# A change to a kernel

A Trainium2 kernel in raw Bass. Each change is traced through the code before it is run; then its result is given, and at the end why.

## The inputs

From the reference program:

~~~python
kernel_name = 'mk_seq_postln_d1_jaxref_r8_3449e5'
~~~

The reference program's inputs, by name, type and shape:

~~~text
L0_attn_x: float32 [2, 1024, 256]
L0_attn_Wq: float32 [256, 256]
L0_attn_Wk: float32 [256, 64]
L0_attn_Wv: float32 [256, 64]
L0_attn_Wo: float32 [256, 256]
L0_ffn_router_w: float32 [8, 256]
L0_ffn_gate_up_proj: float32 [8, 256, 1024]
L0_ffn_down_proj: float32 [8, 512, 256]
L0_ffn_shared_gate_w: float32 [256, 512]
L0_ffn_shared_up_w: float32 [256, 512]
L0_ffn_shared_down_w: float32 [512, 256]
~~~

## The kernel

This version passes the check below. Parts that the changes do not touch are left out, as marked.

~~~python
import concourse.bass as bass
from concourse import mybir
from contextlib import ExitStack
F32 = mybir.dt.float32
BF16 = mybir.dt.bfloat16
I32 = mybir.dt.int32
ALU = mybir.AluOpType
ACT = mybir.ActivationFunctionType
AX = mybir.AxisListType
P = 128
B, T, C = 2, 1024, 256
NTOK = B * T
NH, NG, D = 16, 4, 16
HG = NH // NG
NU = B * NG
E, H, I = 8, 256, 512
KC = C // P
NT = NTOK // P
CH = 512
NCH = NTOK // CH
TPC = CH // P
FC = I // P
NQ = T // P
# ... lines 24 to 29 left out
SUBS = 32
TH = NQ * (P // SUBS - 1)
KROWS = TH0 + TH
assert KROWS <= P
SCALE = float(D) ** -0.5
EPS = 1e-5
MT = NTOK // P + E - 1
NZ = 4
VW = D + 1
VP = 32
STEP = 3
CF_ID, CF_SEL, CF_IOTA, CF_LE, CF_THR = 0, 128, 256, 264, 328
CF_J = CF_THR + NT
CF_TOK = CF_J + MT
CF_N = CF_TOK + NT
CB_ID, CB_MQK, CB_TRI, CB_ONE = 0, 128, 256, 384
# ... lines 46 to 57 left out
def prob_group(s):
    tiles = []
    for j in range(4):
        if s <= j:
            tiles.append((j, 0, j, s, s == 0, s == j))
        else:
            qi, i, at = NQ - 1 - j, s - j - 1, NQ - 2 - 2 * j
# ... lines 65 to 76 left out
A_TILES = row_max_tiles()
NA = len(A_TILES) + 1
HALF_A = min(t for t, tile in enumerate(A_TILES) if tile[0] >= NQ // 2)
GROUPS = 9
SB = 3
# ... lines 82 to 87 stand in the diff
        return u * NA + NA - 1 if last else (u + 1) * NA + LEAD - 1
    if isinstance(u, int) and u == 0:
        return t
    return u * NA + (t - 1 if t < LEAD else t)
def max_stream(u):
    own = [(u, t) for t in range(NA - 1)]
# ... lines 94 to 96 left out
def layer(nc, x_d, xT_d, wq_d, wk_d, wv_d, wo_d, rt_d, gu_d, dn_d, sg_d, su_d, sd_d, cf_d, cb_d, al_d, one_d, zero_d, thq_d, thk_d,
          out_d):
    with ExitStack() as ctx:
        def sb(name, shape, dt=F32):
# ... lines 101 to 109 left out
        ps = ctx.enter_context(nc.psum_tensor("ps", [P, 8, 512], F32))
        wgu = sb("wgu", [P, E * KC * 2 * I])
        qk_or_dn = sb("qk_or_dn", [P, E * FC * H])
        qk16 = qk_or_dn[:, :].bitcast(BF16)
        Q6 = [qk16[:, i * HG * T:(i + 1) * HG * T].rearrange("p (h t) -> p h t", h=HG) for i in range(STEP)]
        k_at = STEP * HG * T
        K6 = [qk16[:, k_at + i * T:k_at + (i + 1) * T] for i in range(STEP)]
        wdn = qk_or_dn
        wsg = sb("wsg", [P, KC, I])
        wsu = sb("wsu", [P, KC, I])
        wsd = sb("wsd", [P, FC, H])
        x_all = sb("x_all", [P, NT, C])
# ... lines 122 to 128 stand in the diff
        yU = sb("yU", [P, 2, 512])
        wq = yU[:, 0, :].rearrange("p (k n) -> p k n", k=KC)
        wkv = yU[:, 1, 0:KC * P].rearrange("p (k n) -> p k n", k=KC)
        wo = sb("wo", [P, KC, C])
        rt = sb("rt", [P, KC, E])
        cf = sb("cf", [P, CF_N])
        cb = sb("cb", [P, CB_N], BF16)
        tmp = sb("tmp", [P, 4096 + 2 * (C + 1)])
        wide16 = wgu[:, 0:DIRECT * 3 * CH].bitcast(BF16)
        wide = [wide16[:, n * 6 * CH:(n + 1) * 6 * CH].rearrange("p (s t) -> p s t", s=6) for n in range(DIRECT)]
        t16 = wgu[:, DIRECT * 3 * CH:DIRECT * 3 * CH + (NJ - DIRECT) * 3 * CH // 2].bitcast(BF16)
        parts0 = {n: t16[:, (n - DIRECT) * 3 * CH:(n - DIRECT + 1) * 3 * CH].rearrange("p (a t) -> p a t", a=3)
                  for n in range(DIRECT, NJ)}
        vT = tmp[NG * D:P, 3840:3840 + CH]
        rest0 = [tmp[:, 2304 + r * CH:2304 + (r + 1) * CH] for r in range(3)]
# ... lines 144 to 152 stand in the diff
        xs = [tmp[:, 4096 + i * (C + 1):4096 + (i + 1) * (C + 1)] for i in range(2)]
        xsT = [tmp[:, 3584 + i * 256:3584 + (i + 1) * 256].rearrange("p (k t) -> p k t", k=KC) for i in range(2)]
        z = [rows[:, i, 0:C] for i in range(NZ)]
# ... lines 156 to 162 left out
        mv = sb("mv", [P, NT, 2])
        rstd = sb("rstd", [P, NT])
        half = sb("half", [P, NT])
        lg = sb("lg", [P, NT, E])
        top = sb("top", [P, NT])
        eq = sb("eq", [P, NT, E])
        first = sb("first", [P, NT])
        oh = sb("oh", [P, NT, E])
        oh16 = sb("oh16", [P, NT, E], BF16)
        score = sb("score", [P, NT])
        many = sb("many", [P, E, NT])
        cnt = sb("cnt", [P, E])
        cum = sb("cum", [P, E, E])
        end = sb("end", [P, E])
        start = sb("start", [P, E])
        place = sb("place", [P, NT, E])
        slotf = sb("slotf", [P, NT])
        slot = sb("slot", [P, NT], I32)
        after = sb("after", [P, MT, E])
        etf = sb("etf", [P, MT])
        et = sb("et", [P, MT], I32)
        tok = sb("tok", [P, MT], I32)
        zst = [sb(f"zst{i}", [P, 6]) for i in range(NZ)]
        zmv = [sb(f"zmv{i}", [P, 2]) for i in range(NZ)]
        zrs = [sb(f"zrs{i}", [P, 1]) for i in range(NZ)]
        idf = cf[:, CF_ID:CF_ID + P]
# ... lines 189 to 194 stand in the diff
        ones = cb[:, CB_ONE:CB_ONE + P]
        s_wq, s_w0, s_x, s_wo, s_wsh, s_wgu, s_wdn = (
            sem(n) for n in ("s_wq", "s_w0", "s_x", "s_wo", "s_wsh", "s_wgu", "s_wdn"))
        s_xT = [sem(f"s_xT{i}") for i in range(NCH)]
# ... lines 199 to 208 left out
        s_st, s_exp, s_mask, s_pv, s_yev = (sem(n) for n in ("s_st", "s_exp", "s_mask", "s_pv", "s_yev"))
        s_yst = [sem(f"s_yst{i}") for i in range(2)]
        s_den, s_rd, s_rds = sem("s_den"), sem("s_rd"), sem("s_rds")
        s_ch = [sem(f"s_ch{i}") for i in range(NCH)]
        s_rb, s_yn, s_op, s_res, s_bn, s_rstd, s_x1, s_tp, s_x1T, s_lg = (
            sem(n) for n in ("s_rb", "s_yn", "s_op", "s_res", "s_bn", "s_rstd", "s_x1", "s_tp", "s_x1T", "s_lg"))
        s_half = sem("s_half")
        s_zero, s_zf = sem("s_zero"), sem("s_zf")
        s_rt, s_oh, s_rank, s_ez, s_score, s_slot, s_xsc = (
            sem(n) for n in ("s_rt", "s_oh", "s_rank", "s_ez", "s_score", "s_slot", "s_xsc"))
        s_sc = sem("s_sc")
        s_g, s_u, s_sg, s_h, s_dn, s_acc = (sem(n) for n in ("s_g", "s_u", "s_sg", "s_h", "s_dn", "s_acc"))
        s_xs = [sem(f"s_xs{i}") for i in range(2)]
        s_et, s_ete, s_eg, s_eu, s_es, s_eh, s_eht, s_ehe, s_ed = (
# ... lines 223 to 236 left out
        def _(sp):
# ... lines 238 to 267 left out
            def load_den(b):
                sp.dma_start(den[:, b * P:(b + 1) * P],
                             yT_d[:, :, D, b * NH:(b + 1) * NH, :].rearrange("a j h t -> (a j) h t")
                             ).then_inc(s_den, 16)
# ... lines 272 to 276 left out
            def load_yT(c):
                b, n = c // 2, D // KC
                for kc in range(KC):
                    for j in range(TPC):
                        sp.dma_start(yTc[c % 3][:, kc, j * P:(j + 1) * P],
                                     yT_d[c % 2, j, kc * n:(kc + 1) * n, b * NH:(b + 1) * NH, :]
                                     ).then_inc(s_ch[c], 16)
# ... lines 284 to 286 left out
            def step(u, k, last=False, more=True):
                if more:
                    sp.wait_ge(s_pv, u * GROUPS + 3)
                    load_unit(u + 2, (k + 2) % STEP)
                store_y(u, 0)
                if not last:
                    max_rows(u + 1, (k + 1) % STEP, u == NU - 2)
                store_y(u, 1)
# ... lines 295 to 344 left out
            for n in range(DIRECT, NJ):
# ... lines 346 to 352 left out
                sp.dma_start(dst[:, r:r + m, col:col + CH].rearrange("a r t -> r a t"),
                             parts0[n][0:m, :, :]).then_inc(s_pw, 16)
            max_rows(0, 0)
# ... lines 356 to 367 stand in the diff
            load_den(1)
# ... lines 369 to 380 stand in the diff
                sp.dma_start(xs[k], xs_d[bass.ds(j * P, P), :]).then_inc(s_xs[k], 16)
            acc_t = acc_d[0:NTOK, :].rearrange("(n p) c -> p n c", p=P)
            for c in range(NCH):
                v = slice(c * TPC, (c + 1) * TPC)
                if c == NCH - 1:
# ... lines 386 to 388 left out
                sp.wait_ge(s_acc, TPC * (c + 1))
                sp.dma_start(acc_t[:, v, :], x_all[:, v, :]).then_inc(s_accd, 16)
# ... lines 391 to 394 left out
            sp.wait_ge(s_accd, 16 * NCH)
            for i in range(NZ):
                sp.wait_ge(s_out[i], 16 * ((MT + NZ - 1 - i) // NZ))
        @block.tensor
        def _(pe):
            pe.wait_ge(s_wq, 16)
            def job(n):
# ... lines 402 to 407 left out
                for kc in range(KC):
                    w = wq[:, kc, k * P:(k + 1) * P] if k < 2 else wkv[:, kc, :]
                    mm = pe.matmul(ps[:, 4 + n % 4, :], w, xTc[:, c, kc, :], start=kc == 0, stop=kc == KC - 1)
                mm.then_inc(s_prj, 1)
            def values(c):
# ... lines 413 to 415 left out
                for t in range(TPC):
                    mm = pe.transpose(ps[:, 3, t * NG * D:(t + 1) * NG * D], vT[:, t * P:(t + 1) * P],
# ... lines 418 to 439 left out
            def score(u, s, p):
                k, i = u % STEP, u * (4 * GROUPS) + 4 * s + p
                _, _, qi, kb, _, _ = prob_group(s)[p]
                if s == 0 and p == 0:
                    pe.wait_ge(s_mrow, u * 48 + 48)
                    pe.wait_ge(s_vs, u + 1)
                pe.wait_ge(s_exp, i + 1)
                o = ps[:, 4 + i % SB, :]
                pe.matmul(o, K6[k][0:KROWS, kb * P:(kb + 1) * P], Q6[k][0:KROWS, :, qi * P:(qi + 1) * P],
                          start=True, stop=True).then_inc(s_st, 1)
            def weigh(u, s):
                pe.wait_ge(s_exp, u * (4 * GROUPS) + 4 * s + 4 + SB)
                if s <= 1:
                    pe.wait_ge(s_yev, u * 2 + s + 1)
                if s < GROUPS - 1:
                    pe.wait_ge(s_mask, u * (GROUPS - 1) + s + 1)
                for p, (j, bank, _, kb, begins, ends) in enumerate(prob_group(s)):
                    mm = pe.matmul(ps[32 * j:32 * j + VP, 2 + bank, :], Vs[:, u % STEP, kb, :],
                                   probs[:, 4 * (s % 3) + p, :], start=begins, stop=ends, skip_group_check=True)
                mm.then_inc(s_pv, 1)
# ... lines 460 to 470 left out
            def step(u):
                todo = max_stream(u + 1)[AHEAD:] if u + 1 < NU else []
                if u + 2 < NU:
                    todo += max_stream(u + 2)[:AHEAD]
                for s in range(1, GROUPS + 1):
                    at = 0
                    for c in ORDER[s - 1]:
                        if c == "M":
                            some(todo, 1)
                        elif c == "W":
                            weigh(u, s - 1)
                        elif s < GROUPS or u + 1 < NU:
                            score(u + s // GROUPS, s % GROUPS, at)
                            at += 1
                assert not todo
# ... lines 486 to 500 left out
                    first_max(n - 1)
            first_max(NJ - 1)
# ... lines 503 to 559 stand in the diff
                k = j % 2
                pe.wait_ge(s_xs[k], (j // 2 + 1) * 16)
                if j >= 1:
                    pe.wait_ge(s_ete, j)
# ... lines 564 to 609 stand in the diff
                e = experts[j] = pe.value_load(et[0:1, j:j + 1], min_val=0, max_val=E - 1)
                pe.wait_ge(s_ete, j + 1)
                if j >= 2:
                    pe.wait_ge(s_eh, j - 1)
                for half_i, done in ((0, s_eg), (1, s_eu)):
                    for kc in range(KC):
                        mm = pe.matmul(ps[:, 2 * k + half_i, :], xsT[k][:, kc, :],
                                       wgu[:, bass.ds(e * (KC * 2 * I) + (kc * 2 * I + half_i * I), I)],
                                       start=kc == 0, stop=kc == KC - 1)
                    mm.then_inc(done, 1)
            def hidden_T(j):
                k = j % 2
                pe.wait_ge(s_eh, j + 1)
                if j >= 2:
                    pe.wait_ge(s_ehe, j - 1)
                for f in range(FC):
                    mm = pe.transpose(ps[:, 4 + k, f * P:(f + 1) * P], eh[k][:, f * P:(f + 1) * P], idf)
                mm.then_inc(s_eht, 1)
            def expert_down(j):
# ... lines 629 to 631 left out
                for f in range(FC):
                    mm = pe.matmul(ps[:, 7, 0:H], ehT[j % 2][:, f, :],
                                   wdn[:, bass.ds(experts[j] * (FC * H) + f * H, H)],
                                   start=f == 0, stop=f == FC - 1)
                mm.then_inc(s_ed, 1)
            pe.wait_ge(s_wgu, 16 * E)
            pe.wait_ge(s_wdn, 16 * E)
# ... lines 639 to 648 left out
        def _(act):
            def put_values(c):
                act.wait_ge(s_vps, c + 1)
                b = c // 2
                for t in range(TPC):
                    kb = (c % 2) * TPC + t
                    ins = act.activation(V_all[:, b * NG:(b + 1) * NG, kb, 0:D],
# ... lines 656 to 658 left out
            for n in range(NJ):
# ... lines 660 to 669 left out
                else:
                    act.activation(parts0[n][0:m, 0, :], ps[0:m, 4 + n % 4, :], ACT.Copy).then_inc(s_ph, 1)
                if k == 2:
                    if c >= 1:
                        act.wait_ge(s_vps, c)
                    act.activation(vT, ps[NG * D:P, 4 + n % 4, :], ACT.Copy).then_inc(s_vT, 1)
                if n and JOBS[n - 1][1] == 2:
                    put_values(JOBS[n - 1][0])
                if n >= ACT_CASTS:
                    act.wait_ge(s_pr, n + 1)
                    act.activation(parts0[n][0:m, 1, :], rest0[n % 3][0:m, :], ACT.Copy).then_inc(s_pm, 1)
            def weights(u, s):
                for p in range(4):
                    act.wait_ge(s_st, u * (4 * GROUPS) + 4 * s + p + 1)
                    if p == 0:
# ... lines 685 to 693 stand in the diff
                        act.activation(yU[:, 0, :], ps[:, 2, :], ACT.Copy).then_inc(s_yev, 1)
                if not last:
                    weights(u + 1, 0)
                act.wait_ge(s_pv, u * GROUPS + GROUPS + 3)
                act.wait_ge(s_yst[1], u * 16 + 16)
                act.activation(yU[:, 1, :], ps[:, 3, :], ACT.Copy).then_inc(s_yev, 1)
# ... lines 700 to 716 stand in the diff
                if j >= 2:
                    act.wait_ge(s_eu, j - 1)
                act.activation(xsT[k].rearrange("p k t -> p (k t)"), ps[:, 6, 0:C], ACT.Copy).then_inc(s_ete, 1)
                act.activation(tok[:, j:j + 1], xs[k][:, C:C + 1], ACT.Copy).then_inc(s_tok, 1)
            def silu(j):
                k = j % 2
                act.wait_ge(s_eg, j + 1)
                if j >= 2:
                    act.wait_ge(s_eh, j - 1)
                act.activation(esG[k], ps[:, 2 * k, :], ACT.Silu).then_inc(s_es, 1)
            def hidden_T(j):
                k = j % 2
                act.wait_ge(s_eht, j + 1)
                if j >= 2:
                    act.wait_ge(s_ed, j - 1)
                act.activation(ehT[k].rearrange("p f t -> p (f t)"), ps[:, 4 + k, :], ACT.Copy).then_inc(s_ehe, 1)
# ... lines 733 to 735 left out
            for j in range(MT):
# ... lines 737 to 742 left out
        def _(dve):
# ... lines 744 to 772 left out
            dve.memset(credit[:, 2:3], 0.0).then_inc(s_yev, 2)
            dve.memset(credit[:, 3:4], 0.0).then_inc(s_yst[0], 16)
            dve.memset(credit[:, 4:5], 0.0).then_inc(s_yst[1], 16)
            def split_max(u):
                dve.wait_ge(s_amax, max_index(u, NA - 2) + 1)
# ... lines 778 to 780 left out
                dve.tensor_scalar(mparts[:, 0, :], m, -1.0, None, ALU.mult).then_inc(s_split, 1)
# ... lines 782 to 787 left out
                dve.tensor_tensor(mparts[:, 2, :], mrest[:], mparts[:, 1, :], ALU.subtract).then_inc(s_mparts, 1)
            def turned_max(u):
                dve.wait_ge(s_aps, max_index(u, NA - 1, u == NU - 1) + 1)
                if u > 0:
# ... lines 792 to 797 stand in the diff
                    if t == NA - 1:
                        turned_max(v)
                    else:
# ... lines 801 to 859 stand in the diff
                dve.wait_ge(s_u, n + 1)
                if f == 0 and c >= 2:
# ... lines 862 to 904 stand in the diff
                dve.wait_ge(s_eu, j + 1)
                if j >= 2:
                    dve.wait_ge(s_eht, j - 1)
                dve.tensor_tensor(eh[k], esG[k], ps[:, 2 * k + 1, :], ALU.mult).then_inc(s_eh, 1)
            def add_rows(j):
                k = j % NZ
                dve.wait_ge(s_ed, j + 1)
                dve.wait_ge(s_zin[k], (j // NZ + 1) * 16)
                dve.tensor_tensor(z[k], ps[:, 7, 0:H], z[k], ALU.add).then_inc(s_z, 1)
# ... lines 914 to 917 left out
            def finish(j):
# ... lines 919 to 921 left out
                dve.tensor_scalar(z[k], z[k], zmv[k][:, 0:1], zrs[k][:], ALU.subtract, ALU.mult).then_inc(s_fin, 1)
# ... lines 923 to 931 left out
        def _(pool):
# ... lines 933 to 969 left out
            def zero_slots():
                pool.wait_ge(s_zero, 1 + NZ)
                xs_t = xs_d.rearrange("(n p) c -> p n c", p=P)
                pool.dma_start(xs_t[:, 0:NT, :], rows[:]).then_inc(s_zf, 16)
                pool.dma_start(xs_t[:, NT:MT, :], rows[:, 0:MT - NT, :]).then_inc(s_zf, 16)
                pool.dma_start(acc_d[NTOK:NTOK + NZ, :], rows[0:NZ, 0, 0:C]).then_inc(s_zf, 16)
            zero = pool.to_reg(0.0)
            def mask_probs(u, s):
                pool.wait_ge(s_exp, u * (4 * GROUPS) + 4 * s + 1 + SB)
# ... lines 979 to 987 stand in the diff
                    if s == 3 and u == NU - 2:
                        zero_slots()
                    if s in (3, 5) and u == 0:
                        load_half_x(s // 5)
                    if s in (3, 5) and u == 1:
# ... lines 993 to 1013 stand in the diff
                                        None).then_inc(s_sc, 16)
            pool.wait_ge(s_sc, 16 * NT)
            pool.wait_ge(s_accd, 16 * NCH)
# ... lines 1017 to 1022 left out
            def spread_of(j):
                k = j % NZ
                pool.wait_ge(s_zmv, j + 1)
                pool.tensor_scalar(zrs[k][:], zmv[k][:, 1:2], EPS, None, ALU.add).then_inc(s_zrs, 1)
                pool.wait_ge(s_zrs, 2 * j + 1)
                pool.tensor_tensor(zrs[k][:], zrs[k][:], half[:, 0:1], ALU.pow).then_inc(s_zrs, 1)
# ... lines 1029 to 1041 left out
def constants():
    bf16 = mybir.dt.np(BF16)
    import numpy as np
    cf = np.zeros((P, CF_N), np.float32)
# ... lines 1046 to 1070 left out
    at = np.array([t for t in range(T) if t % P and t % SUBS == 0])
# ... lines 1072 to 1095 left out
~~~

## The check

Each version is built for the chip and then run in the instruction-level simulator with its race detector on. The run must end, and the outputs must be finite and agree with the reference within bounds. A version can fail by a data race, a semaphore race, a deadlock, NaN or inf, wrong values, a read of memory that it has not written, or a refusal by the build. The simulator fills memory that was never written with NaN and refuses most reads of bytes that still belong to an earlier tile. The race detector takes semaphore waits and drains, with what follows from them, as order. Queue order serves between TensorE's matmuls and transposes, except in the row-tile case below; on another engine it does not order a compute instruction's write after an earlier compute instruction's read, whatever the distance. It also counts as data races, when nothing orders them, two engines on one PSUM bank and 32-partition quadrant, reads included; two matmuls from different row tiles of one tiling mode into one bank and quadrant; and two Pool instructions in which different Q7 cores both read or both write the same 16 partitions, the cores being counted from each operand's start partition. A wait on an engine's compute instruction covers its earlier compute instructions. Most reads of SBUF or PSUM bytes last written under another tensor's name are refused, padding included.

## Change 1, to the kernel above

~~~diff
--- before.py
+++ after.py
@@ -82,6 +82,8 @@
 LEAD, AHEAD = 3, 15
 LONG, SHORT = "SMSMSMWMSM", "SMSMSMWMS"
 ORDER = (SHORT, LONG) * 4 + (SHORT,)
+ROUTE_OPS = 7
+LAST_ORDER = ("SSSWS", "SSSWS", "SRSSWRS", "SPSPSPWPS", "SPSPSPWPS", "SSSWS", "STSSWS", "SLSSWS", "W")
 assert NA % 2 == 0 and GROUPS % STEP == 0 and sum(o.count("M") for o in ORDER) == NA
 def max_index(u, t, last=False):
     if t == NA - 1:
@@ -122,7 +124,8 @@
         probs = sb("probs", [P, 3 * 4, 512])
         pr2 = probs[:, :, :].rearrange("p a b -> p (a b)")
         xTc = pr2[:, 0:NCH * KC * CH].rearrange("p (c k t) -> p c k t", c=NCH, k=KC)
-        x1T = pr2[:, 0:KC * NTOK].rearrange("p (k t) -> p k t", k=KC)
+        x1T = [qk_or_dn[:, 2 * KC * T:3 * KC * T].rearrange("p (k t) -> p k t", k=KC),
+               pr2[:, 0:KC * T].rearrange("p (k t) -> p k t", k=KC)]
         rows = sb("rows", [P, NT, C + 1])
         V_all = sb("V_all", [P, NU, NQ, VW])
         Vs = sb("Vs", [P, STEP, NQ, VP])
@@ -144,9 +147,9 @@
         yTc = [tmp[:, i * 1024:(i + 1) * 1024].rearrange("p (k t) -> p k t", k=KC) for i in range(3)]
         rdc = [tmp[0:NH, 3072 + i * CH:3072 + (i + 1) * CH] for i in range(2)]
         den = tmp[:, 4096:4096 + 256]
-        hT = tmp[:, 0:2048].rearrange("p (f t) -> p f t", f=FC)
-        hT0 = tmp[:, 3072:3584]
-        sG = [tmp[:, 2048 + i * 512:2048 + (i + 1) * 512] for i in range(2)]
+        hT = pr2[:, 2048:4096].rearrange("p (f t) -> p f t", f=FC)
+        sG = [pr2[:, 4096 + i * 512:4096 + (i + 1) * 512] for i in range(2)]
+        hT0 = pr2[:, 5120:5632]
         esG = [tmp[:, i * 512:(i + 1) * 512] for i in range(2)]
         eh = [tmp[:, 1024 + i * 512:1024 + (i + 1) * 512] for i in range(2)]
         ehT = [tmp[:, 2048 + i * 512:2048 + (i + 1) * 512].rearrange("p (f t) -> p f t", f=FC) for i in range(2)]
@@ -189,6 +192,15 @@
         sel = cf[0:NH, CF_SEL:CF_SEL + P]
         def hidden_part(c, f):
             return hT0 if f == 0 and c % 2 else hT[:, f, :]
+        def x1T_part(c):
+            return x1T[c // 2][:, :, (c % 2) * CH:(c % 2 + 1) * CH]
+        spread_bank = (0, 1, 6, 7)
+        turn_bank = ((1, 7), (1, 7), (6, 7), (6, 7))
+        logit_bank = (0, 6)
+        def project_bank(n):
+            return n % 2 if n >= NT // 2 else (7, 0)[n % 2]
+        def gate_bank(n):
+            return 2 if n % 2 else 4
         id16 = cb[:, CB_ID:CB_ID + P]
         mask_qk = cb[:, CB_MQK:CB_MQK + P]
         tri = cb[:, CB_TRI:CB_TRI + P]
@@ -356,12 +368,14 @@
             sp.wait_ge(s_kw, 64)
             sp.wait_ge(s_pw, 16 * (NJ - DIRECT))
             for u in range(NU):
+                if u == NU - 2:
+                    load_den(0)
+                    for c in range(2):
+                        load_yT(c)
                 step(u, u % STEP, last=u == NU - 1, more=u + 2 < NU)
                 if u == NU - 2:
-                    load_den(0)
                     store_rden(0)
                     for c in range(2):
-                        load_yT(c)
                         load_rden(c)
             for i in range(2):
                 sp.wait_ge(s_yst[i], 16 * (NU + 1))
@@ -369,12 +383,14 @@
             load_yT(2)
             store_rden(1)
             for c in range(2, NCH):
-                if c == 3:
-                    sp.wait_ge(s_op, TPC)
-                    load_yT(c)
                 sp.wait_ge(s_rb, c - 1)
                 load_rden(c)
-            for e in range(E):
+                if c == 2:
+                    sp.wait_ge(s_op, TPC)
+                    load_yT(3)
+            for e in (0, 1, 2, 3, 6, 7, 4, 5):
+                if e == 4:
+                    sp.wait_ge(s_u, 2 * FC)
                 sp.dma_start(wdn[:, e * FC * H:(e + 1) * FC * H].rearrange("p (f n) -> p f n", f=FC),
                              dn_d[e].rearrange("(f p) n -> p f n", p=P)).then_inc(s_wdn, 16)
             def load_tile(j, k):
@@ -503,57 +519,89 @@
             some(max_stream(1)[:AHEAD], AHEAD)
             for p in range(4):
                 score(0, 0, p)
-            for u in range(NU):
-                step(u)
             def spread(c):
                 pe.wait_ge(s_ch[c], 16 * (KC * TPC + 1))
                 if c >= 2:
-                    pe.wait_ge(s_yn, c - 1)
-                pe.matmul(ps[:, c % 2, :], sel, rdc[c % 2], start=True, stop=True).then_inc(s_rb, 1)
-            def project(c):
-                pe.wait_ge(s_yn, c + 1)
-                for t in range(TPC):
-                    n = c * TPC + t
-                    at = TPC - 1 - t if c % 2 else t
-                    if n >= 2:
-                        pe.wait_ge(s_res, n - 1)
-                    for kc in range(KC):
-                        mm = pe.matmul(ps[:, 2 + n % 2, 0:C], yTc[c % 3][:, kc, at * P:(at + 1) * P], wo[:, kc, :],
-                                       start=kc == 0, stop=kc == KC - 1)
-                    mm.then_inc(s_op, 1)
-            def route(c):
+                    pe.wait_ge(s_x1T, KC * 2)
+                pe.matmul(ps[:, spread_bank[c], :], sel, rdc[c % 2], start=True, stop=True).then_inc(s_rb, 1)
+            def project(n):
+                c, t = n // TPC, n % TPC
+                at = TPC - 1 - t if c % 2 else t
+                if t == 0:
+                    pe.wait_ge(s_yn, c + 1)
+                if n == NT // 2:
+                    pe.wait_ge(s_rt, 1)
+                if n >= 2:
+                    pe.wait_ge(s_res, n - 1)
+                for kc in range(KC):
+                    mm = pe.matmul(ps[:, project_bank(n), 0:C], yTc[c % 3][:, kc, at * P:(at + 1) * P], wo[:, kc, :],
+                                   start=kc == 0, stop=kc == KC - 1)
+                mm.then_inc(s_op, 1)
+            def turn(c):
                 pe.wait_ge(s_x1, c + 1)
                 if c >= 1:
                     pe.wait_ge(s_x1T, KC * c)
                 for kc in range(KC):
                     for t in range(TPC):
-                        mm = pe.transpose(ps[:, 4 + kc, t * P:(t + 1) * P],
+                        mm = pe.transpose(ps[:, turn_bank[c][kc], t * P:(t + 1) * P],
                                           x_all[:, c * TPC + t, kc * P:(kc + 1) * P], idf)
                     mm.then_inc(s_tp, 1)
-                pe.wait_ge(s_x1T, KC * (c + 1))
+            def logits(c):
+                pe.wait_ge(s_x1T, KC * (c + 1 if c < 2 else NCH))
                 for t in range(TPC):
-                    n = c * TPC + t
+                    at = (c % 2) * TPC + t
                     for kc in range(KC):
-                        mm = pe.matmul(ps[:, 6, n * E:(n + 1) * E], x1T[:, kc, n * P:(n + 1) * P], rt[:, kc, :],
+                        mm = pe.matmul(ps[:, logit_bank[c // 2], at * E:(at + 1) * E],
+                                       x1T[c // 2][:, kc, at * P:(at + 1) * P], rt[:, kc, :],
                                        start=kc == 0, stop=kc == KC - 1)
                 mm.then_inc(s_lg, 1)
+            def last_step():
+                u, spreads, projects = NU - 1, 0, 0
+                pe.wait_ge(s_wo, 32)
+                for s in range(1, GROUPS + 1):
+                    at = 0
+                    for c in LAST_ORDER[s - 1]:
+                        if c == "S":
+                            score(u, s, at)
+                            at += 1
+                        elif c == "W":
+                            weigh(u, s - 1)
+                        elif c == "R":
+                            spread(spreads)
+                            spreads += 1
+                        elif c == "P":
+                            project(projects)
+                            projects += 1
+                        elif c == "T":
+                            turn(0)
+                        else:
+                            logits(0)
+            for u in range(NU - 1):
+                step(u)
+            last_step()
             def gate_up(n):
                 c, f = n // FC, n % FC
+                if n == 0:
+                    pe.wait_ge(s_exp, SB + NU * 4 * GROUPS)
+                if n == 1:
+                    pe.wait_ge(s_yev, 2 * NU + 2)
                 if n >= 2:
                     pe.wait_ge(s_h, n - 1)
                 for w, bank, done in ((wsg, 0, s_g), (wsu, 1, s_u)):
                     for kc in range(KC):
-                        mm = pe.matmul(ps[:, bank + 2 * (n % 2), :], w[:, kc, f * P:(f + 1) * P],
-                                       x1T[:, kc, c * CH:(c + 1) * CH], start=kc == 0, stop=kc == KC - 1)
+                        mm = pe.matmul(ps[:, gate_bank(n) + bank, :], w[:, kc, f * P:(f + 1) * P],
+                                       x1T_part(c)[:, kc, :], start=kc == 0, stop=kc == KC - 1)
                     mm.then_inc(done, 1)
             def down(c):
                 pe.wait_ge(s_h, FC * (c + 1))
                 for t in range(TPC):
                     n = c * TPC + t
+                    if n == 0:
+                        pe.wait_ge(s_res, NT)
                     if n >= 2:
                         pe.wait_ge(s_acc, n - 1)
                     for f in range(FC):
-                        mm = pe.matmul(ps[:, 4 + n % 2, 0:H], hidden_part(c, f)[:, t * P:(t + 1) * P], wsd[:, f, :],
+                        mm = pe.matmul(ps[:, n % 2, 0:H], hidden_part(c, f)[:, t * P:(t + 1) * P], wsd[:, f, :],
                                        start=f == 0, stop=f == FC - 1)
                     mm.then_inc(s_dn, 1)
             def rows_T(j):
@@ -564,46 +612,47 @@
                 for kc in range(KC):
                     mm = pe.transpose(ps[:, 6, kc * P:(kc + 1) * P], xs[k][:, kc * P:(kc + 1) * P], idf)
                 mm.then_inc(s_et, 1)
-            pe.wait_ge(s_wo, 32)
-            pe.wait_ge(s_yev, 2 * NU + 2)
-            spread(0)
-            for c in range(NCH):
-                if c % 2 == 0:
-                    spread(c + 1)
-                project(c)
-                if c >= 1:
-                    route(c - 1)
-                if c == 1:
-                    spread(2)
+            def rank():
+                pe.wait_ge(s_oh, 2)
+                flat = oh16[:, :, :].rearrange("p n e -> p (n e)")
+                pe.matmul(ps[:, 7, 0:NT * E], tri, flat, start=True, stop=False, skip_group_check=True)
+                for n in range(NT - 1):
+                    later = ps[:, 7, (n + 1) * E:NT * E].rearrange("p (n e) -> p n e", e=E)
+                    pe.matmul(later, ones, oh16[:, n:n + 1, :].broadcast_to([P, NT - 1 - n, E]), start=False,
+                              stop=n == NT - 2, skip_group_check=True)
+                for n in range(NT):
+                    mm = pe.matmul(ps[:, 6, 256:256 + E], ones, oh16[:, n, :], start=n == 0, stop=n == NT - 1)
+                mm.then_inc(s_rank, 1)
             pe.wait_ge(s_wsh, 48)
             gate_up(0)
-            route(NCH - 1)
-            pe.wait_ge(s_res, NT)
+            turn(1)
             gate_up(1)
-            pe.wait_ge(s_oh, 1)
-            flat = oh16[:, :, :].rearrange("p n e -> p (n e)")
-            pe.matmul(ps[:, 7, 0:NT * E], tri, flat, start=True, stop=False, skip_group_check=True)
-            for n in range(NT - 1):
-                later = ps[:, 7, (n + 1) * E:NT * E].rearrange("p (n e) -> p n e", e=E)
-                pe.matmul(later, ones, oh16[:, n:n + 1, :].broadcast_to([P, NT - 1 - n, E]), start=False,
-                          stop=n == NT - 2, skip_group_check=True)
-            for n in range(NT):
-                mm = pe.matmul(ps[:, 6, 256:256 + E], ones, oh16[:, n, :], start=n == 0, stop=n == NT - 1)
-            mm.then_inc(s_rank, 1)
+            logits(1)
             gate_up(2)
             gate_up(3)
-            for c in range(NCH):
-                if c + 1 < NCH:
-                    gate_up(FC * (c + 1))
-                    gate_up(FC * (c + 1) + 1)
-                else:
+            spread(2)
+            spread(3)
+            for n in range(NT // 2, NT):
+                project(n)
+            down(0)
+            turn(2)
+            gate_up(4)
+            turn(3)
+            gate_up(5)
+            logits(2)
+            logits(3)
+            gate_up(6)
+            rank()
+            gate_up(7)
+            for c in range(1, NCH):
+                if c == NCH - 1:
                     pe.wait_ge(s_slot, 1)
                     rows_T(0)
                     rows_T(1)
                 down(c)
                 if c + 1 < NCH:
-                    gate_up(FC * (c + 1) + 2)
-                    gate_up(FC * (c + 1) + 3)
+                    for f in range(FC):
+                        gate_up(FC * (c + 1) + f)
             experts = {}
             def expert_up(j):
                 k = j % 2
@@ -685,9 +734,15 @@
                         act.wait_ge(s_pv, u * GROUPS + s + 1)
                     act.activation(probs[:, 4 * (s % 3) + p, :], ps[:, 4 + (4 * s + p) % SB, :], ACT.Exp, scale=SCALE
                                    ).then_inc(s_exp, 1)
+            def copy_turned(c):
+                for kc in range(KC):
+                    act.wait_ge(s_tp, KC * c + kc + 1)
+                    act.activation(x1T_part(c)[:, kc, :], ps[:, turn_bank[c][kc], :], ACT.Copy).then_inc(s_x1T, 1)
             def step(u, last=False):
                 for s in range(1, GROUPS):
                     weights(u, s)
+                    if last and s == GROUPS - 2:
+                        copy_turned(0)
                     if s == 4:
                         act.wait_ge(s_pv, u * GROUPS + 4 + 3)
                         act.wait_ge(s_yst[0], u * 16 + 16)
@@ -700,17 +755,23 @@
             weights(0, 0)
             for u in range(NU):
                 step(u, last=u == NU - 1)
-            for c in range(NCH):
-                for kc in range(KC):
-                    act.wait_ge(s_tp, KC * c + kc + 1)
-                    act.activation(x1T[:, kc, c * CH:(c + 1) * CH], ps[:, 4 + kc, :], ACT.Copy).then_inc(s_x1T, 1)
-            act.wait_ge(s_rt, 2)
-            act.activation(score[:], top[:], ACT.Exp, scale=-1.0).then_inc(s_ez, 1)
+            def odds(b):
+                v = slice(b * NT // 2, (b + 1) * NT // 2)
+                act.wait_ge(s_rt, ROUTE_OPS * b + 2)
+                act.activation(score[:, v], top[:, v], ACT.Exp, scale=-1.0).then_inc(s_ez, 1)
             for n in range(NCH * FC):
                 act.wait_ge(s_g, n + 1)
                 if n >= 2:
                     act.wait_ge(s_h, n - 1)
-                act.activation(sG[n % 2], ps[:, 2 * (n % 2), :], ACT.Silu).then_inc(s_sg, 1)
+                if n == 4:
+                    copy_turned(2)
+                if n == 5:
+                    copy_turned(3)
+                act.activation(sG[n % 2], ps[:, gate_bank(n), :], ACT.Silu).then_inc(s_sg, 1)
+                if n == 0:
+                    copy_turned(1)
+                if n in (1, 5):
+                    odds(n // 5)
             def rows_T(j):
                 k = j % 2
                 act.wait_ge(s_et, j + 1)
@@ -792,6 +853,9 @@
                     dve.wait_ge(s_mrow, u * 48)
                 dve.tensor_copy(mrow[:], ps[0:3 * HG * NQ, a_bank(u, NA - 1), 0:P // 2].bitcast(BF16)
                                 ).then_inc(s_amax, 1)
+            def invert(b):
+                dve.wait_ge(s_den, 16 * (b + 1))
+                dve.reciprocal(den[:, b * P:(b + 1) * P], den[:, b * P:(b + 1) * P]).then_inc(s_rd, 1)
             split_max(0)
             for u in range(1, NU):
                 for v, t in max_stream(u):
@@ -801,59 +865,54 @@
                         reduce_tile(v, t)
                         if t == NA - 2:
                             split_max(v)
-            def invert(b):
-                dve.wait_ge(s_den, 16 * (b + 1))
-                dve.reciprocal(den[:, b * P:(b + 1) * P], den[:, b * P:(b + 1) * P]).then_inc(s_rd, 1)
-            invert(0)
+                        if u == NU - 1 and t == NA - 9:
+                            invert(0)
             def normalise(c):
                 dve.wait_ge(s_rb, c + 1)
-                dve.tensor_tensor(yTc[c % 3], yTc[c % 3], ps[:, c % 2:c % 2 + 1, :].broadcast_to([P, KC, CH]), ALU.mult
+                dve.tensor_tensor(yTc[c % 3], yTc[c % 3],
+                                  ps[:, spread_bank[c]:spread_bank[c] + 1, :].broadcast_to([P, KC, CH]), ALU.mult
                                   ).then_inc(s_yn, 1)
             def residual(c):
                 for n in range(c * TPC, (c + 1) * TPC):
                     dve.wait_ge(s_op, n + 1)
-                    dve.tensor_tensor(x_all[:, n, :], ps[:, 2 + n % 2, 0:C], x_all[:, n, :], ALU.add).then_inc(s_res, 1)
+                    dve.tensor_tensor(x_all[:, n, :], ps[:, project_bank(n), 0:C], x_all[:, n, :], ALU.add
+                                      ).then_inc(s_res, 1)
                     dve.wait_ge(s_res, n + 1)
                     dve.bn_stats(bst[:, n, :], x_all[:, n, :]).then_inc(s_bn, 1)
                 for i, n in enumerate(range(c * TPC, (c + 1) * TPC)):
                     dve.wait_ge(s_bn, 2 * TPC * c + i + 1)
                     dve.bn_aggr(mv[:, n, :], bst[:, n, :]).then_inc(s_bn, 1)
             def scale_rows(c):
+                dve.wait_ge(s_rstd, c + 1)
                 for n in range(c * TPC, (c + 1) * TPC):
                     ins = dve.tensor_scalar(x_all[:, n, :], x_all[:, n, :], mv[:, n, 0:1], rstd[:, n:n + 1],
                                             ALU.subtract, ALU.mult)
-                return ins
-            dve.wait_ge(s_x, 32)
-            normalise(0)
-            for c in range(NCH):
-                if c % 2 == 0:
-                    normalise(c + 1)
-                residual(c)
-                if c == 0:
-                    invert(1)
-                if c == 1:
-                    normalise(2)
-                dve.wait_ge(s_rstd, c + 1)
-                scale_rows(c).then_inc(s_x1, 1)
+                ins.then_inc(s_x1, 1)
             count = [0]
             def chain(ins):
                 count[0] += 1
                 ins.then_inc(s_rt, 1)
                 dve.wait_ge(s_rt, count[0])
-            def over_e(ap):
-                return ap.rearrange("p (n o) -> p n o", o=1).broadcast_to([P, NT, E])
-            iota = cf[:, CF_IOTA:CF_IOTA + E].rearrange("p (o e) -> p o e", o=1).broadcast_to([P, NT, E])
-            dve.wait_ge(s_lg, NCH)
-            chain(dve.tensor_copy(lg[:, :, :].rearrange("p n e -> p (n e)"), ps[:, 6, 0:NT * E]))
-            chain(dve.tensor_reduce(top[:], lg[:], AX.X, ALU.max))
-            chain(dve.tensor_tensor(eq[:], lg[:], over_e(top[:]), ALU.is_equal))
-            chain(dve.tensor_tensor(eq[:], eq[:], iota, ALU.mult))
-            chain(dve.tensor_reduce(first[:], eq[:], AX.X, ALU.min))
-            chain(dve.tensor_tensor(oh[:], iota, over_e(first[:]), ALU.is_equal))
-            dve.tensor_copy(oh16[:], oh[:]).then_inc(s_oh, 1)
-            dve.wait_ge(s_ez, 1)
-            chain(dve.tensor_scalar(score[:], score[:], 1.0, None, ALU.add))
-            dve.reciprocal(score[:], score[:]).then_inc(s_score, 1)
+            def choose(b):
+                v = slice(b * NT // 2, (b + 1) * NT // 2)
+                shape = [P, NT // 2, E]
+                top_e = top[:, v].rearrange("p (n o) -> p n o", o=1).broadcast_to(shape)
+                first_e = first[:, v].rearrange("p (n o) -> p n o", o=1).broadcast_to(shape)
+                iota = cf[:, CF_IOTA:CF_IOTA + E].rearrange("p (o e) -> p o e", o=1).broadcast_to(shape)
+                dve.wait_ge(s_lg, 2 * b + 2)
+                chain(dve.tensor_copy(lg[:, v, :].rearrange("p n e -> p (n e)"),
+                                      ps[:, logit_bank[b], 0:NT // 2 * E]))
+                chain(dve.tensor_reduce(top[:, v], lg[:, v, :], AX.X, ALU.max))
+                chain(dve.tensor_tensor(eq[:, v, :], lg[:, v, :], top_e, ALU.is_equal))
+                chain(dve.tensor_tensor(eq[:, v, :], eq[:, v, :], iota, ALU.mult))
+                chain(dve.tensor_reduce(first[:, v], eq[:, v, :], AX.X, ALU.min))
+                chain(dve.tensor_tensor(oh[:, v, :], iota, first_e, ALU.is_equal))
+                dve.tensor_copy(oh16[:, v, :], oh[:, v, :]).then_inc(s_oh, 1)
+            def confidence(b):
+                v = slice(b * NT // 2, (b + 1) * NT // 2)
+                dve.wait_ge(s_ez, b + 1)
+                chain(dve.tensor_scalar(score[:, v], score[:, v], 1.0, None, ALU.add))
+                dve.reciprocal(score[:, v], score[:, v]).then_inc(s_score, 1)
             def hidden(n):
                 c, f = n // FC, n % FC
                 dve.wait_ge(s_sg, n + 1)
@@ -862,43 +921,70 @@
                     dve.wait_ge(s_dn, TPC * (c - 1))
                 elif f >= 1 and c >= 1:
                     dve.wait_ge(s_dn, TPC * c)
-                dve.tensor_tensor(hidden_part(c, f), sG[n % 2], ps[:, 2 * (n % 2) + 1, :], ALU.mult).then_inc(s_h, 1)
-            for n in range(2):
-                hidden(n)
-            dve.wait_ge(s_rank, 1)
-            chain(dve.tensor_copy(cnt[:], ps[:, 6, 256:256 + E]))
-            chain(dve.tensor_tensor(many[:], cnt[:, :].rearrange("p (e o) -> p e o", o=1).broadcast_to([P, E, NT]),
-                                    cf[:, CF_THR:CF_THR + NT].rearrange("p (o n) -> p o n", o=1)
-                                    .broadcast_to([P, E, NT]), ALU.is_gt))
-            chain(dve.tensor_reduce(cnt[:], many[:], AX.X, ALU.add))
-            chain(dve.tensor_tensor(cum[:], cnt[:, :].rearrange("p (o e) -> p o e", o=1).broadcast_to([P, E, E]),
-                                    cf[:, CF_LE:CF_LE + E * E].rearrange("p (a b) -> p a b", a=E), ALU.mult))
-            chain(dve.tensor_reduce(end[:], cum[:], AX.X, ALU.add))
-            chain(dve.tensor_tensor(start[:], end[:], cnt[:], ALU.subtract))
-            chain(dve.tensor_scalar(start[:], start[:], float(P), None, ALU.mult))
-            chain(dve.tensor_tensor(place[:], ps[:, 7, 0:NT * E].rearrange("p (n e) -> p n e", e=E),
-                                    start[:, :].rearrange("p (o e) -> p o e", o=1).broadcast_to([P, NT, E]), ALU.add))
-            chain(dve.tensor_tensor(place[:], place[:], oh[:], ALU.mult))
-            chain(dve.tensor_reduce(slotf[:], place[:], AX.X, ALU.add))
-            chain(dve.tensor_copy(slot[:], slotf[:]))
-            chain(dve.tensor_tensor(after[:], cf[:, CF_J:CF_J + MT].rearrange("p (j o) -> p j o", o=1)
-                                    .broadcast_to([P, MT, E]),
-                                    end[:, :].rearrange("p (o e) -> p o e", o=1).broadcast_to([P, MT, E]), ALU.is_ge))
-            chain(dve.tensor_reduce(etf[:], after[:], AX.X, ALU.add))
-            chain(dve.tensor_scalar(etf[:], etf[:], float(E - 1), None, ALU.min))
-            dve.tensor_copy(et[:], etf[:]).then_inc(s_slot, 1)
-            for n in range(2, FC):
-                hidden(n)
-            for c in range(NCH):
-                if c + 1 < NCH:
-                    hidden(FC * (c + 1))
+                dve.tensor_tensor(hidden_part(c, f), sG[n % 2], ps[:, gate_bank(n) + 1, :], ALU.mult).then_inc(s_h, 1)
+            def accumulate(c):
                 for n in range(c * TPC, (c + 1) * TPC):
                     dve.wait_ge(s_dn, n + 1)
                     dve.wait_ge(s_xsc, n + 2)
-                    dve.tensor_tensor(x_all[:, n, :], ps[:, 4 + n % 2, 0:H], x_all[:, n, :], ALU.add).then_inc(s_acc, 1)
+                    dve.tensor_tensor(x_all[:, n, :], ps[:, n % 2, 0:H], x_all[:, n, :], ALU.add).then_inc(s_acc, 1)
+            def slots():
+                dve.wait_ge(s_rank, 1)
+                chain(dve.tensor_copy(cnt[:], ps[:, 6, 256:256 + E]))
+                chain(dve.tensor_tensor(many[:], cnt[:, :].rearrange("p (e o) -> p e o", o=1).broadcast_to([P, E, NT]),
+                                        cf[:, CF_THR:CF_THR + NT].rearrange("p (o n) -> p o n", o=1)
+                                        .broadcast_to([P, E, NT]), ALU.is_gt))
+                chain(dve.tensor_reduce(cnt[:], many[:], AX.X, ALU.add))
+                chain(dve.tensor_tensor(cum[:], cnt[:, :].rearrange("p (o e) -> p o e", o=1).broadcast_to([P, E, E]),
+                                        cf[:, CF_LE:CF_LE + E * E].rearrange("p (a b) -> p a b", a=E), ALU.mult))
+                chain(dve.tensor_reduce(end[:], cum[:], AX.X, ALU.add))
+                chain(dve.tensor_tensor(start[:], end[:], cnt[:], ALU.subtract))
+                chain(dve.tensor_scalar(start[:], start[:], float(P), None, ALU.mult))
+                chain(dve.tensor_tensor(place[:], ps[:, 7, 0:NT * E].rearrange("p (n e) -> p n e", e=E),
+                                        start[:, :].rearrange("p (o e) -> p o e", o=1).broadcast_to([P, NT, E]), ALU.add))
+                chain(dve.tensor_tensor(place[:], place[:], oh[:], ALU.mult))
+                chain(dve.tensor_reduce(slotf[:], place[:], AX.X, ALU.add))
+                chain(dve.tensor_copy(slot[:], slotf[:]))
+                chain(dve.tensor_tensor(after[:], cf[:, CF_J:CF_J + MT].rearrange("p (j o) -> p j o", o=1)
+                                        .broadcast_to([P, MT, E]),
+                                        end[:, :].rearrange("p (o e) -> p o e", o=1).broadcast_to([P, MT, E]), ALU.is_ge))
+                chain(dve.tensor_reduce(etf[:], after[:], AX.X, ALU.add))
+                chain(dve.tensor_scalar(etf[:], etf[:], float(E - 1), None, ALU.min))
+                dve.tensor_copy(et[:], etf[:]).then_inc(s_slot, 1)
+            dve.wait_ge(s_x, 32)
+            normalise(0)
+            normalise(1)
+            residual(0)
+            residual(1)
+            scale_rows(0)
+            scale_rows(1)
+            hidden(0)
+            invert(1)
+            hidden(1)
+            choose(0)
+            confidence(0)
+            hidden(2)
+            hidden(3)
+            normalise(2)
+            normalise(3)
+            residual(2)
+            residual(3)
+            scale_rows(2)
+            scale_rows(3)
+            accumulate(0)
+            hidden(4)
+            hidden(5)
+            choose(1)
+            confidence(1)
+            hidden(6)
+            slots()
+            hidden(7)
+            for c in range(1, NCH):
                 if c + 1 < NCH:
-                    for n in range(1, FC):
-                        hidden(FC * (c + 1) + n)
+                    hidden(FC * (c + 1))
+                accumulate(c)
+                if c + 1 < NCH:
+                    for f in range(1, FC):
+                        hidden(FC * (c + 1) + f)
             def hidden_rows(j):
                 k = j % 2
                 dve.wait_ge(s_es, j + 1)
@@ -979,9 +1065,17 @@
                 tile = probs[:, 4 * (s % 3), :].rearrange("p (h t) -> p h t", h=HG)
                 pool.affine_select(tile, tile, [[0, HG], [1, P]], ALU.is_ge, zero, base=0, channel_multiplier=-1
                                    ).then_inc(s_mask, 1)
+            def inverse_root(c, done, value, out_sem, n_out):
+                v = slice(c * TPC, (c + 1) * TPC)
+                pool.wait_ge(done, value)
+                pool.tensor_scalar(rstd[:, v], mv[:, v, 1], EPS, None, ALU.add).then_inc(s_half, 1)
+                pool.wait_ge(s_half, n_out)
+                pool.tensor_tensor(rstd[:, v], rstd[:, v], half[:, v], ALU.pow).then_inc(out_sem, 1)
             for u in range(NU):
                 for s in range(GROUPS - 1):
                     mask_probs(u, s)
+                    if u == NU - 1 and s in (5, 7):
+                        inverse_root(s // 7, s_bn, 2 * TPC * (s // 7 + 1), s_rstd, s // 7 + 2)
                     if s == 1 and u + 2 < NU:
                         pool.wait_ge(s_pv, u * GROUPS + 3)
                         values(u + 2, (u + 2) % STEP)
@@ -993,21 +1087,17 @@
                         load_weights(s // 5)
                     if s in (3, 5) and 2 <= u < NU - 2:
                         load_gate_up(2 * u - 4 + s // 5)
-            def inverse_root(c, done, value, out_sem, n_out):
-                v = slice(c * TPC, (c + 1) * TPC)
-                pool.wait_ge(done, value)
-                pool.tensor_scalar(rstd[:, v], mv[:, v, 1], EPS, None, ALU.add).then_inc(s_half, 1)
-                pool.wait_ge(s_half, n_out)
-                pool.tensor_tensor(rstd[:, v], rstd[:, v], half[:, v], ALU.pow).then_inc(out_sem, 1)
-            for c in range(NCH):
-                inverse_root(c, s_bn, 2 * TPC * (c + 1), s_rstd, c + 2)
-            pool.wait_ge(s_slot, 1)
-            pool.wait_ge(s_score, 1)
             pool.wait_ge(s_zf, 48)
             pool.tensor_copy(rows[:, :, C], cf[:, CF_TOK:CF_TOK + NT]).then_inc(s_xsc, 1)
-            for n in range(NT):
-                pool.tensor_scalar(rows[:, n, 0:C], x_all[:, n, :], score[:, n:n + 1], None, ALU.mult
-                                   ).then_inc(s_xsc, 1)
+            for b in range(B):
+                pool.wait_ge(s_score, b + 1)
+                for n in range(b * NT // 2, (b + 1) * NT // 2):
+                    pool.tensor_scalar(rows[:, n, 0:C], x_all[:, n, :], score[:, n:n + 1], None, ALU.mult
+                                       ).then_inc(s_xsc, 1)
+                if b == 0:
+                    for c in range(2, NCH):
+                        inverse_root(c, s_bn, 2 * TPC * (c + 1), s_rstd, c + 2)
+            pool.wait_ge(s_slot, 1)
             for n in range(NT):
                 pool.wait_ge(s_xsc, n + 2)
                 pool.indirect_dma_start(xs_d, bass.IndirectOffsetOnAxis(ap=slot[:, n:n + 1], axis=0), rows[:, n, :],
~~~

### Trace

1. The hunks in order.
 - Constants: `ROUTE_OPS = 7` and `LAST_ORDER`, nine strings.
 - `x1T` is split: batch 0 in `qk_or_dn` columns 4096:6144, batch 1 in `pr2` 0:2048. `hT`, `sG` and `hT0` move from `tmp` to `pr2` 2048:5632.
 - Helpers pick banks: spread (0,1,6,7), turn (1,7)/(6,7), logits 0/6, project 7/0 then 0/1, gate 4/2.
 - SP: `load_den(0)` and `load_yT(0..1)` go before step 6; `wdn` loads are reordered, with a wait `s_u >= 8` before experts 4 and 5.
 - PE: `last_step`, per-tile `project`, `turn`, `logits`, `rank`, and a new tail order of `gate_up` and `down`; `down` now uses banks 0 and 1.
 - ACT: `copy_turned` and `odds` are interleaved with silu.
 - DVE: `invert(0)` goes into the max stream; `choose`, `confidence`, `accumulate` and `slots` get a new tail order.
 - Pool: `inverse_root` goes into unit 7 and between the scaled rows.

2. `LAST_ORDER` counts. The first eight strings hold four S each and the ninth none; W appears nine times, R twice, P eight times, T and L once each. `score(7, s, at)` covers s = 1..8 with at = 0..3. The counts close.

3. Does the early `load_den(0)` read `yT_d` before it is stored? It needs units 0..3. `store_y(5, ·)` follows ACT's copies of unit 5, which waited on `s_yst` at `5*16+16` = 96. With the credit of 16, that means stores 0..4 have landed, provided the partly hidden `store_y` waits on `s_yev`. Units 0..3 are covered. Which hidden lines use `tmp` 0:2048 during the units is not printed.

4. `x1T[0]` against Q, K and `wdn`. `Q6[2]` is fp32 columns 4096:6144, last used by unit 5 (5 % 3 = 2); unit 7 uses slot 1, columns 2048:4096. `copy_turned(0)` runs in unit 7 after `s_tp`, which PE increments after unit 5's scores. Experts 4 and 5 overlay exactly these columns and wait for `s_u >= 8`, reached by `gate_up(7)`, after `logits(0)` and `logits(1)`. This closes.

5. `hT`, `sG` and `hT0` against `probs`. `sG[0]` is slot 8, read by `weigh(7, 8)`. `silu(0)` waits on `s_g >= 1`, incremented by `gate_up(0)` after that weigh on PE. Pool's last mask is in slot 4, which is `hT` f = 0; `weigh(7, 7)` waited on `s_mask`, and `hidden(0)` follows through `s_g` and `s_sg`. This closes.

6. Banks in the last unit. `score(7, 0)` waited on `s_mrow` 384, so the max tiles have been read. `spread(0)` and `spread(1)` use banks 0 and 1. `project(1)` writes bank 0 after `s_yn >= 1`. `turn(0)` writes banks 1 and 7 after `s_x1 >= 1`, and DVE reaches that after `residual(0)` and `residual(1)`, which read projects 0..7. `logits(0)` writes bank 0, and the same wait covers `project(7)`. `project(8)` returns to bank 0 after `s_rt >= 1`, the copy of the logits. `spread(2)` and `spread(3)` write banks 6 and 7 after `s_x1T >= 4` and after `gate_up(0)` waited for every exp. No conflict is found here.

7. Does the last unit block? `turn(0)` at s = 7 needs `s_x1` 1, hence `s_rstd` 1, hence Pool's `inverse_root(0, ...)` after `mask_probs(7, 5)`. That needs `s_bn` 8, from projects 0..3 at s = 4. `logits(0)` at s = 8 needs `copy_turned(0)`, after `weights(7, 7)`, whose scores all precede it. Pool's second call needs `s_bn` 16, from projects 4..7 at s = 5. All of these move.

8. The straight-line tail, first part. DVE `hidden(0)` needs `gate_up(0)`. `invert(1)` lets SP run `store_rden(1)` and load c = 2, 3. `choose(0)` waits `s_lg >= 2`, from `logits(1)`, which needs `copy_turned(1)` after `silu(0)`. `odds(0)` waits `s_rt >= 2` and `odds(1)` waits 9; each batch chains 6 + 1 = 7 increments, so the targets are right.

9. Middle part. `down(0)` waits `s_h` 4 and `s_res` 16, then n = 2 waits `s_acc` 1 and n = 3 waits 2. DVE reaches `accumulate(0)` after `scale_rows(3)`, which needs Pool's `inverse_root(3)`, sent after the first eight rows. Nothing there needs a later PE instruction, so `s_acc` reaches 4. Then `turn(2)`, `gate_up(4)`, `turn(3)`, `gate_up(5)` pair with ACT's `copy_turned(2)` at n = 4 and `copy_turned(3)` at n = 5. `logits(2)` waits `s_x1T` 8. `rank` waits `s_oh` 2, from `choose(1)`. `gate_up(7)` and `hidden(7)` follow, so `s_h` = 8.

10. Do the closing loops agree at c = 1? PE now runs `down(c)` and only then `for f in range(FC): gate_up(FC * (c + 1) + f)`. The removed code issued `gate_up(FC * (c + 1))` and the next one before `down(c)`. DVE keeps `hidden(FC * (c + 1))` before `accumulate(c)`. By hand, with `s_acc` = 4:
 - PE `down(1)`: `s_h >= 8` holds. n = 4 waits `s_acc >= 3` and passes; n = 5 waits 4 and passes; n = 6 waits `s_acc >= 5`.
 - The fifth `s_acc` is `accumulate(1)` at n = 4 on DVE.
 - DVE stands before it at `hidden(8)`, whose first wait is `dve.wait_ge(s_sg, n + 1)`, that is 9.
 - ACT's ninth silu waits `act.wait_ge(s_g, n + 1)`, 9.
 - The ninth `s_g` is `gate_up(8)`, which PE issues after all of `down(1)`.
 The cycle is PE on DVE, DVE on ACT, ACT on PE.

11. Can anything else supply the fifth `s_acc`? The printed increment is only in `accumulate`. SP's use, `sp.wait_ge(s_acc, TPC * (c + 1))`, expects exactly four per chunk, so there is no starting credit. The two banks of `down` explain the depth of two: n = 4 and 5 go through and n = 6 cannot. PE takes its waits and matmuls in program order; the Trainium skill on the tensor engine lets only weight loads be pulled ahead, so `gate_up(8)` cannot overtake. The cycle is closed.

12. Remaining places. `hidden(5)` waits `s_dn >= 4`, met by `down(0)`. SP waits in the loop over c for `s_acc >= 8` and stays there. Pool needs `s_slot`, which arrives before the stall, so its scatter is not the cause.

13. Weighing. The printed lines checked before the stall show no race, and the waits of steps 3 to 9 order the reused columns and banks. The cycle of step 10 follows from fixed program orders on three engines and occurs on every schedule. The forecast is that the run stops in `down(1)` at n = 6, with DVE waiting at `hidden(8)` and ACT waiting for the ninth `s_g`.

Verdict before the run: it deadlocks (chance of passing: 3 in 100).

### Result

The version deadlocked.

~~~text
DeadlockException: Deadlock detected!
simulate(): machine quiescent with 40 timeline(s) still parked — deadlock:
  Core 0: DVE waits for ACT, ACT waits for PE, PE waits for DVE.
  Core 0: DVE is stuck at I-6714 (EventSemaphore, just before kernel.py:924): s_sg (Sem177) is 8 and must be >= 9. ACT I-5452 (Activation, kernel.py:770) would add 1, but comes 1 instruction after I-5451, where ACT is stuck; 7 more instructions would add to it.
  Core 0: ACT 
~~~

## Trying a fix

Step 10 found it: DVE's s_sg of 8, needing 9, is `hidden(8)` waiting on ACT; the message is then cut. Separately, `down` now ends in banks 0 and 1, which `expert_up(0)` overwrites without any printed wait for `accumulate(3)`, likely a race.

~~~diff
--- before.py
+++ after.py
@@ -646,5 +646,8 @@
             gate_up(7)
             for c in range(1, NCH):
-                if c == NCH - 1:
+                if c + 1 < NCH:
+                    gate_up(FC * (c + 1))
+                    gate_up(FC * (c + 1) + 1)
+                else:
                     pe.wait_ge(s_slot, 1)
                     rows_T(0)
@@ -652,5 +655,5 @@
                 down(c)
                 if c + 1 < NCH:
-                    for f in range(FC):
+                    for f in range(2, FC):
                         gate_up(FC * (c + 1) + f)
             experts = {}
@@ -686,4 +689,5 @@
             pe.wait_ge(s_wgu, 16 * E)
             pe.wait_ge(s_wdn, 16 * E)
+            pe.wait_ge(s_acc, NT)
             expert_up(0)
             pe.wait_ge(s_acc, NT)
~~~

`gate_up(8)` and `gate_up(9)` need `s_h` 7 and 8, both reached before `down(1)`; 12 and 13 need 11 and 12, reached after `accumulate(1)`. Each part is still issued once. The wait for `s_acc` 16 needs only `down(3)` and Pool's scaled rows, so it adds no cycle. The left-out expert lines, and reused memory that the stall kept from being reached, remain the risk; a pass is likely. Chance of passing: 86 in 100.

The patched version passed the check.

The run confirms that the ring is gone and that the patched version passes in the simulator; it was not run on a chip. The bank hazard and the hunk `pe.wait_ge(s_acc, NT)` were not tested alone. The cause's "without any printed wait for `accumulate(3)`" is too wide: `down(3)` waits up to `s_acc` 14, covering its first two tiles. Given up are `down(1)` before `gate_up(8)` and `gate_up(9)`, `down(2)` before `gate_up(12)` and `gate_up(13)`, and the overlap of `expert_up(0)` with the last two reads. By the printed waits, only `gate_up(8)` and `gate_up(12)` had to move ahead to open the ring (not run).

## Why change 1 failed

The deciding rule comes from the code: waits in each engine's program order form a cycle. Before the change, two gate tiles of the next chunk stood ahead of `down(c)`. The Trainium skill on the tensor engine lets only weight loads move ahead of matmuls, so a chip would hang too (not run).

The trace in hindsight. Step 10 decided it. The deciding counts of steps 10 and 11 hold.

Step 3 rested on hidden parts of `store_y` and hidden users of `tmp`; the pass supports those reads in the simulator only.

One place after the stall was not examined in the trace. `down(3)` now uses banks 0 and 1, and its last tile waits only for `s_acc` 14, while `expert_up(0)` writes the same two banks. No printed wait of the failing version ahead of `expert_up(0)` covers the last two `accumulate` reads; its own `pe.wait_ge(s_acc, NT)`, shown as context in the patch, comes just after that call. A bank race there is likely (not run). Before the change `down` used banks 4 and 5, which `hidden_T` writes after a wait on `s_eh` that DVE raises after `accumulate(3)`. The patched version waits for `s_acc` 16 before the experts, which orders both reads first.

To carry over. When per-chunk work is reordered on one engine, replay the new loop against the consumer's order at the first trip past the buffer depth: here two PSUM banks let two tiles of `down` through, and the third needed a DVE step queued behind work PE had not yet issued. When a stage moves to other banks, check also who writes those banks next.
